# A change to a kernel

A Trainium2 kernel in raw Bass. Each change is traced through the code before it is run; then its result is given, and at the end why.

## The inputs

The reference program's inputs, by name, type and shape:

~~~text
x: float32 [32, 128, 256]
ctx_1024: float32 [32, 128, 256]
fside_1x16xSxS2_0: float32 [1, 16, 128, 128]
mask_BxS2_bk0: bool [32, 128]
g_xattn: float32 [1]
g_ffn: float32 [1]
L0_xattn_q_w: float32 [256, 256]
L0_xattn_q_b: float32 [256]
L0_xattn_k_w: float32 [256, 256]
L0_xattn_k_b: float32 [256]
L0_xattn_v_w: float32 [256, 256]
L0_xattn_v_b: float32 [256]
L0_xattn_o_w: float32 [256, 256]
L0_xattn_o_b: float32 [256]
L0_ffn_router_w: float32 [8, 256]
L0_ffn_expert_bias: float32 [8]
L0_ffn_w1: float32 [8, 512, 256]
L0_ffn_w3: float32 [8, 512, 256]
L0_ffn_w2: float32 [8, 256, 512]
L0_ffn_sw1: float32 [2, 512, 256]
L0_ffn_sw3: float32 [2, 512, 256]
L0_ffn_sw2: float32 [2, 256, 512]
~~~

## The kernel

This version passes the check below. Parts that the changes do not touch are left out, as marked.

~~~python
from contextlib import ExitStack
import concourse.bass as bass
from concourse import mybir
ALU = mybir.AluOpType
ACT = mybir.ActivationFunctionType
AX = mybir.AxisListType
F32 = mybir.dt.float32
F16 = mybir.dt.float16
BF16 = mybir.dt.bfloat16
I32 = mybir.dt.int32
U8 = mybir.dt.uint8
P = 128
B, S, D = 32, 128, 256
NH, HD = 16, 16
E, NSH, HID = 8, 2, 512
C = D // P
KC = HID // P
NPAIR = B // 2
QUAD = 4
NQ = NH // QUAD
SLOT_TILES = 72
HALF = B // 2
CHUNK = 1024
NCHUNK = 3 * (NSH + E)
PRE_CHUNKS = 0
# ... lines 26 to 33 stand in the diff
MAX_CLAMP = 60000.0
ROW_MASK, ROW_MAX = 64, 96
def build(nc, x, ctxT, bias_q, bias_t, mask, maskT, g_att, g_ffn, attw, qkb, vb, ob,
          rw, eb, wall, out):
    es = ExitStack()
    with es:
        def sb(name, shape, dt):
            return es.enter_context(nc.sbuf_tensor(name, shape, dt))
        def sem(name):
            return es.enter_context(nc.semaphore(name))
        xs = sb("xs", [P, B, D], F32)
# ... lines 45 to 56 stand in the diff
        rwh = sb("rwh", [P, C, E], F16)
        rwl = sb("rwl", [P, C, E], F16)
        ebr = sb("ebr", [P, E], F32)
        WBYTES = NCHUNK * CHUNK * 4
        ATT_AT = (PRE_CHUNKS + ATT_CHUNKS) * CHUNK * 4
# ... lines 62 to 83 left out
        QS = [carve([NH, 2 * S], F16, 2) for _ in range(2)]
        KS = [carve([NH, 2 * S], F16, 2) for _ in range(2)]
        prob_all = carve([4 * QUAD, S], F32, 4)
        prob = [prob_all[:, QUAD * k:QUAD * k + QUAD, :] for k in range(4)]
        prob_lo = [carve([QUAD, S], F16, 2) for _ in range(4)]
        xn = carve([2, D], F32, 4)
        xnh = carve([C, 2, S], F16, 2)
        xnl = carve([C, 2, S], F16, 2)
        cf = [carve([C, 2, S], F32, 4) for _ in range(2)]
        ch = carve([C, 2, S], F16, 2)
        cl = carve([C, 2, S], F16, 2)
# ... lines 95 to 109 left out
        qkbias = carve([4], F32, 4)
        vbr = carve([D], F32, 4)
        obr = carve([D], F32, 4)
        nmask = carve([B], F32, 4)
        mraw = carve([B], U8, 1)
        mrow_raw = carve([S], U8, 1)
        mrow16 = carve([S], F16, 2)
        cursor[0] = WBYTES
        rows = [carve([D], F32, 4) for _ in range(2)]
# ... lines 119 to 140 left out
        pb = [es.enter_context(nc.psum_tensor(f"bank{i}", [P, 512], F32)) for i in range(8)]
# ... lines 142 to 145 left out
        m_scr = nc.dram_tensor("m_scr", (B, S), F16).ap()
        xslots = nc.dram_tensor("xslots", (SLOT_TILES * P, D), F32).ap()
        yslots = nc.dram_tensor("yslots", (SLOT_TILES * P, D), F32).ap()
        ysv = yslots.rearrange("(t p) d -> t p d", p=P)
        x_in = [sem(f"x_in{q}") for q in range(4)]
        const_in = sem("const_in")
        const_rows = sem("const_rows")
        idents = sem("idents")
        stage_in = [sem("stage_in0"), sem("stage_in1")]
        stage_hi = sem("stage_hi")
        stage_lo = sem("stage_lo")
        setup_dve = sem("setup_dve")
# ... lines 158 to 167 stand in the diff
        xh_ready = sem("xh_ready")
        xl_ready = sem("xl_ready")
        ch_ready = sem("ch_ready")
        cl_ready = sem("cl_ready")
        q_mm = sem("q_mm")
        k_mm = sem("k_mm")
        v_mm = sem("v_mm")
# ... lines 175 to 204 left out
        x1_ready = sem("x1_ready")
# ... lines 206 to 208 left out
        def flat(a):
            return a.rearrange("p a b -> p (a b)")
# ... lines 211 to 213 left out
        def front_parts(k):
            if k < 2:
                return awh_f[:, bass.ts(k, CHUNK)], awl_f[:, bass.ts(k, CHUNK)]
            if k < 4:
                return bq_f[:, bass.ts(k - 2, CHUNK)], None
            return bth_f[:, bass.ts(k - 4, CHUNK)], btl_f[:, bass.ts(k - 4, CHUNK)]
        def weight_parts(w):
            return (wparts[:, bass.ds(w * (2 * CHUNK), CHUNK)],
                    wparts[:, bass.ds(w * (2 * CHUNK) + CHUNK, CHUNK)])
        def lows(n):
            return (n if n <= 2 else 2 if n <= 4 else n - 2) if isinstance(n, int) else n - 2
        def act_high(act, k, slot, dst):
            act.wait_ge(stage_in[slot], k)
            nc.scalar.activation(dst, stage[:, slot, :], ACT.Copy).then_inc(stage_hi, 1)
        def pool_low(pool, n, slot, hi, lo):
            pool.wait_ge(stage_hi, n)
            nc.gpsimd.tensor_tensor(lo, stage[:, slot, :], hi, ALU.subtract).then_inc(stage_lo, 1)
# ... lines 231 to 238 left out
        def known(i):
            return isinstance(i, int)
        def before(i, n):
            return i >= n if known(i) else True
        def upto(i, n):
            return i <= n if known(i) else True
        R1, RE, R2 = B, B + HALF, B + HALF + SLOT_TILES
# ... lines 246 to 249 left out
        rows_made = sem("rows_made")
        rows_in = [sem("rows_in0"), sem("rows_in1")]
        tr_mm = sem("tr_mm")
# ... lines 253 to 260 left out
        dve_passed = sem("dve_passed")
# ... lines 262 to 274 left out
        y_out = [sem("y_out0"), sem("y_out1")]
        gathered = [sem("gathered0"), sem("gathered1")]
# ... lines 277 to 286 stand in the diff
            sect = sect or section(r)
            return {"1": 2 * (r - R1) + 1, "E": r - RE + UE, "2": 2 * (r - R2) + 1 + U2}[sect]
        def steps(r, sect):
# ... lines 290 to 305 left out
        def _(sp):
            def wait_stage_slot(n):
                sp.wait_ge(stage_hi, n - 1)
                sp.sem_inc(sp_passed, 1)
                sp.wait_ge(stage_lo, lows(n - 1))
# ... lines 311 to 339 stand in the diff
                    sp.dma_start(scr[p].rearrange("s (c p) t -> p s c t", p=P), parts).then_inc(sent, 16)
            def stack(i, p):
                if before(i, 2):
                    sp.wait_ge(st_mm, 8 * i - 8)
                for scr, dst, sent, arrived, order in ((q_scr, QS[p], q_out, qs_in[p], (0, 0, 1)),
                                                       (k_scr, KS[p], k_out, ks_in[p], (0, 1, 0))):
                    sp.wait_ge(sent, 16 * i + 16)
                    for j, part in enumerate(order):
                        sp.dma_start(dst[HD * j:HD * j + HD],
                                     scr[p, part].rearrange("(h d) t -> d h t", d=HD)).then_inc(arrived, 16)
                row = m_scr[bass.ds(2 * i, 2), :].rearrange("b t -> (b t)").partition_broadcast(NH)
                sp.dma_start(KS[p][ROW_MASK:ROW_MASK + 1], row.unsqueeze(0)).then_inc(ks_in[p], 16)
# ... lines 352 to 359 stand in the diff
            def body(i, p, k):
                if upto(i, NPAIR - 3):
                    sp.wait_ge(ch_ready, i + 1)
                    sp.wait_ge(cl_ready, i + 1)
# ... lines 364 to 370 left out
                wait_stage_slot(FRONT + PRE_CHUNKS + i)
                load_stage(p, wall[bass.ds(i + PRE_CHUNKS, 1)].rearrange("a p n -> (a p) n"))
            pair_loop(sp, body)
# ... lines 374 to 380 stand in the diff
            def load_rows(t, p):
                sp.wait_ge(tr_mm, t + RE - 1)
                sp.dma_start(rows[p], xsv[bass.ds(t, 1)].rearrange("a p d -> (a p) d")).then_inc(rows_in[p], 16)
            with sp.Fori(0, SLOT_TILES // 2) as k:
# ... lines 385 to 394 left out
            sp.wait_ge(res_out, 16 * B)
        @block.gpsimd
        def _(pool):
            nc.gpsimd.memset(ident[:, :], 0.0).then_inc(idents, 1)
            nc.gpsimd.memset(ident16[:, :], 0.0).then_inc(idents, 1)
            pool.wait_ge(idents, 2)
            nc.gpsimd.affine_select(out=ident[:, :], in_=ident[:, :], compare_op=ALU.not_equal, fill=1.0,
# ... lines 402 to 428 stand in the diff
                for b in range(2):
                    nc.gpsimd.tensor_copy(vh[p][:, b, :, HD], nmask[:, bass.ds(2 * i + b, 1)].to_broadcast([P, NH])).then_inc(vmask_ready, 1)
            def add_output_bias(i):
                pool.wait_ge(xn_ready, 2 * i + 2)
# ... lines 433 to 440 stand in the diff
                    context_low(i + 1, 1 - p)
                add_output_bias(i)
                if upto(i, NPAIR - 2):
# ... lines 444 to 449 stand in the diff
            nc.gpsimd.memset(ones, 1.0).then_inc(route_const, 1)
            nc.gpsimd.iota(iota_e, [[1, E]], base=0, channel_multiplier=0,
                           allow_small_or_imprecise_dtypes=True).then_inc(route_const, 1)
            nc.gpsimd.iota(iota_t, [[1, SLOT_TILES]], base=0, channel_multiplier=0,
                           allow_small_or_imprecise_dtypes=True).then_inc(route_const, 1)
# ... lines 455 to 466 stand in the diff
                nc.gpsimd.tensor_copy(slot_idx[p], slots[:, :, bass.ds(j, 1)].rearrange("p s a -> p (s a)"))\
                    .then_inc(idx_ready, 1)
                pool.wait_ge(idx_ready, n + 1)
                pool.sem_inc(pool_passed, 1)
            def scatter(j, p, used):
                pool.wait_ge(srow_made, j + 1)
                indices(j, j, p, scattered, used)
                for s in range(2):
# ... lines 475 to 485 stand in the diff
                if known(half) and half < 1:
# ... lines 487 to 496 left out
            gather(2, HALF, 0, 1)
            with pool.Fori(2, HALF) as k:
                gather(2 * k - 1, k, 1, k - 1)
                gather(2 * k, k + HALF - 1, 0, k)
# ... lines 501 to 516 stand in the diff
                    act.wait_ge(v_mm, i)
                nc.scalar.activation(ch.rearrange("p c b t -> p (c b t)"), cf[p].rearrange("p c b t -> p (c b t)"),
                                     ACT.Copy).then_inc(ch_ready, 1)
            def xn_high(i):
                act.wait_ge(xt_mm, i + 1)
                if before(i, 1):
                    act.wait_ge(q_mm, i)
                nc.scalar.activation(xnh, psT[:, :].rearrange("p (b c t) -> p c b t", b=2, c=C),
                                     ACT.Copy).then_inc(xh_ready, 1)
            def qk_high(i):
                for ps, parts, col, mm, sent, ready in ((psQ, qp, 0, q_mm, q_out, qh_ready),
                                                        (psK, kp, 2, k_mm, k_out, kh_ready)):
                    act.wait_ge(mm, i + 1)
                    if before(i, 1):
                        act.wait_ge(sent, 16 * i)
                    for m in range(C):
                        nc.scalar.activation(parts[:, 0, m, :], ps[:, bass.ts(m, 2 * S)], ACT.Identity,
                                             bias=qkbias[:, col + m:col + m + 1]).then_inc(ready, 1)
# ... lines 535 to 541 left out
            def max_row(i, b):
# ... lines 543 to 545 left out
                nc.scalar.activation(mrow[0:NH, b, :], psC[0:NH, 384:512], ACT.Copy, scale=-1.0).then_inc(mrow_ready, 1)
            def out_high(i):
                act.wait_ge(ot_mm, i + 1)
# ... lines 549 to 559 stand in the diff
                    out_high(i - 1)
# ... lines 561 to 566 stand in the diff
                    v_high(i + 1, 1 - p)
                for n in range(8):
                    act.wait_ge(st_mm, 8 * i + n + 1)
                    if before(i, 1) or n >= 4:
                        act.wait_ge(pv_mm, 8 * i + n - 3)
                    nc.scalar.activation(flat(prob[n % 4]), pb[6 + n % 2][:, :], ACT.Exp).then_inc(prob_ready, 1)
# ... lines 573 to 577 left out
            act.wait_ge(x1_ready, B)
            def split_high(r, p, sect=None):
                act.wait_ge(tr_mm, r + 1)
                if not (known(r) and r < 2):
                    if (sect or section(r - 2)) == "R":
                        act.wait_ge(router_mm, r - 1)
# ... lines 584 to 610 stand in the diff
            def copy_y(t, p, k):
                act.wait_ge(y_mm, t + UE + 1)
                if not (known(k) and k < 1):
                    act.wait_ge(y_out[p], 16 * k)
                nc.scalar.activation(ysb[p], pb[1 + 5 * p][:, 0:D], ACT.Copy).then_inc(y_copied, 1)
                act.wait_ge(y_copied, t + 1)
                act.dma_start(ysv[bass.ds(t, 1)].rearrange("a p d -> (a p) d"), ysb[p]).then_inc(y_out[p], 16)
            def body(r, p, sect, prev, nxt, k):
                for u, first_unit, last in steps(r, sect):
                    q = p if sect == "E" else 1 - first_unit
                    act.wait_ge(h1_mm, u + 1)
                    if not (known(u) and u < 2):
                        act.wait_ge(hid_ready, u - 1)
# ... lines 624 to 629 stand in the diff
        @block.tensor
        def _(pe):
            mm = nc.tensor.matmul
            def transpose_xn(i):
                pe.wait_ge(xn_ready, 2 * i + 2)
                if before(i, 1):
                    pe.wait_ge(xl_ready, i)
                if before(i, 2):
                    pe.wait_ge(onl_ready, i - 1)
                for b in range(2):
                    for c in range(C):
                        k = b * C + c
                        last = nc.tensor.transpose(psT[:, bass.ts(k, P)], xn[:, b, bass.ts(c, P)], ident[:, :])
                last.then_inc(xt_mm, 1)
            def project_qk(ps, j, act_h, act_l, done):
                for m in range(C):
                    for c in range(C):
                        for w, a in ((awh, act_h), (awh, act_l), (awl, act_h)):
                            last = mm(ps[:, bass.ts(m, 2 * S)], w[:, j, c, bass.ts(m, P)],
# ... lines 649 to 652 left out
            def project(i):
                pe.wait_ge(xl_ready, i + 1)
                if before(i, 1):
                    pe.wait_ge(v32_ready, i)
                project_qk(psQ, 0, xnh, xnl, q_mm)
                pe.wait_ge(cl_ready, i + 1)
                if before(i, 3):
                    pe.wait_ge(x1_ready, 2 * i - 4)
                project_qk(psK, 1, ch, cl, k_mm)
                pe.wait_ge(ql_ready, 2 * i + 2)
                for b in range(2):
                    for c in range(C):
                        for a, w in ((ch, awh), (cl, awh), (ch, awl)):
                            last = mm(psQ[:, bass.ts(b, D)], a[:, c, b, :], w[:, 2, c, :],
                                      start=(c == 0 and a is ch and w is awh),
                                      stop=(c == C - 1 and w is awl))
                last.then_inc(v_mm, 1)
# ... lines 670 to 708 left out
            def values(i, p, n):
# ... lines 710 to 718 left out
                for h in range(QUAD):
# ... lines 720 to 723 left out
                    last = mm(o, prob_lo[n % 4][:, h, :], vh[p][:, b, hh, :], start=False, stop=True)
                last.then_inc(pv_mm, 1)
            def transpose_out(i):
                pe.wait_ge(on_ready, 2 * i + 2)
                pe.wait_ge(xl_ready, min(i + 2, NPAIR) if known(i) else i + 2)
                for k in range(2 * C):
                    last = nc.tensor.transpose(psT[:, bass.ts(k, P)], on.rearrange("p b d -> p (b d)")[:, bass.ts(k, P)],
                                               ident[:, :])
                last.then_inc(ot_mm, 1)
            def project_out(i):
                pe.wait_ge(onl_ready, i + 1)
                pe.wait_ge(kl_ready, min(2 * i + 6, 2 * NPAIR) if known(i) else 2 * i + 6)
                for b in range(2):
                    for c in range(C):
                        for a, w in ((onh, awh), (onl, awh), (onh, awl)):
                            last = mm(psK[:, bass.ts(b, D)], a[:, b * C + c, :], w[:, 3, c, :],
                                      start=(c == 0 and a is onh and w is awh),
# ... lines 741 to 750 stand in the diff
                    transpose_out(i - 1)
                scores(i, p, 1, k)
                transpose_max(i, 0)
                if upto(i, NPAIR - 2):
# ... lines 755 to 766 left out
            transpose_out(NPAIR - 1)
            project_out(NPAIR - 1)
            pe.wait_ge(x1_ready, B)
# ... lines 770 to 777 stand in the diff
                    last = nc.tensor.transpose(pb[7 * p][:, bass.ts(c, P)], rows[p][:, bass.ts(c, P)], ident[:, :])
                last.then_inc(tr_mm, 1)
            def router(r, p):
# ... lines 781 to 783 left out
                for c in range(C):
                    for a, w in ((xh[p], rwh), (xl[p], rwh), (xh[p], rwl)):
                        last = mm(pb[2 + p][:, 0:E], a[:, c, :], w[:, c, :],
# ... lines 787 to 844 left out
            def body(r, p, sect, prev, nxt, k):
# ... lines 846 to 852 left out
                for j, (u, first, last) in enumerate(steps(r, sect)):
# ... lines 854 to 870 left out
                    elif prev == "E":
                        wait_y_bank(r - 1, None if known(r) else sect)
                        before_at = at_of[0] if p else at_of[-1] if sect == "E" else at_of[1]
                        down(u - 1, 1 - q, 1 - p, before_at, True, True)
                    elif prev is not None:
                        down(u - 1, 1 - q, 1 - p, shared2, False, True)
            moe_loop(pe, body)
            down(UTOT - 1, 1, 1, shared2, False, True)
# ... lines 879 to 919 stand in the diff
                                ALU.subtract).then_inc(xl_ready, 1)
# ... lines 921 to 966 left out
            def out_low(i):
                dve.wait_ge(onh_ready, i + 1)
                V.tensor_tensor(flat(onl), psT[:, :], flat(onh), ALU.subtract).then_inc(onl_ready, 1)
            def residual(i):
                dve.wait_ge(o_mm, i + 1)
                dve.wait_ge(xb_ready, 2 * i + 2)
                for b in range(2):
# ... lines 974 to 984 stand in the diff
                    out_low(i - 1)
                maxima(i, 1)
                if upto(i, NPAIR - 2):
                    xn_low(i + 1)
                    qk_low(i + 1)
# ... lines 990 to 997 stand in the diff
                normalise_heads(i, 0)
# ... lines 999 to 1003 left out
            residual(NPAIR - 1)
            dve.wait_ge(x1_ready, B)
            def row(j):
                return xs[:, bass.ds(j, 1), :].rearrange("p a d -> p (a d)")
# ... lines 1008 to 1029 stand in the diff
            lg = rt[:, 0]
            def logits(r, p):
# ... lines 1032 to 1054 stand in the diff
            def link(ins):
                step[0] += 1
                ins.then_inc(route, 1)
# ... lines 1058 to 1062 left out
            src = lg
            for k in range(2):
# ... lines 1065 to 1072 left out
                if k == 0:
                    link(V.scalar_tensor_tensor(out=rt[:, 4], in0=hot, scalar=-3.0e38, in1=lg, op0=ALU.mult, op1=ALU.add))
                    src = rt[:, 4]
# ... lines 1076 to 1116 left out
            link(V.tensor_scalar(te_s, te_s, float(3 * 2 * CHUNK), None, ALU.mult))
            assert link(V.tensor_copy(te, te_s)) == ROUTE_STEPS
            dve.wait_ge(exp_ready, 1)
            link(V.tensor_scalar(sm[:, 8], sm[:, 5], 1.0, None, ALU.add))
# ... lines 1121 to 1129 stand in the diff
                make_rows(srow[p], j, srow_made)
            def combine(n, j, p, half):
                dve.wait_ge(gathered[p], 32 * (half + 1))
                V.scalar_tensor_tensor(out=row(j), in0=yg[p][:, 0, :], scalar=sm[:, 10, bass.ds(j, 1)], in1=row(j),
                                       op0=ALU.mult, op1=ALU.add).then_inc(comb_a, 1)
                dve.wait_ge(comb_a, n + 1)
                V.scalar_tensor_tensor(out=row(j), in0=yg[p][:, 1, :], scalar=sm[:, 11, bass.ds(j, 1)], in1=row(j),
                                       op0=ALU.mult, op1=ALU.add).then_inc(comb_b, 1)
# ... lines 1138 to 1144 stand in the diff
                for j, (u, first, last) in enumerate(steps(r, sect)):
                    q = p if sect == "E" else j
# ... lines 1147 to 1194 left out
    wall = np.stack([chunked(transposed(w)) for w in (w1, w3, w2)], axis=1).reshape(NCHUNK, P, CHUNK)
# ... lines 1196 to 1199 left out
    mask = a["mask_BxS2_bk0"]
# ... lines 1201 to 1223 left out
~~~

## The check

Each version is built for the chip and then run in the instruction-level simulator with its race detector on. The run must end, and the outputs must be finite and agree with the reference within bounds. A version can fail by a data race, a semaphore race, a deadlock, NaN or inf, wrong values, a read of memory that it has not written, or a refusal by the build. The simulator fills memory that was never written with NaN and refuses most reads of bytes that still belong to an earlier tile. The race detector takes semaphore waits and drains, with what follows from them, as order. Queue order serves between TensorE's matmuls and transposes, except in the row-tile case below; on another engine it does not order a compute instruction's write after an earlier compute instruction's read, whatever the distance. It also counts as data races, when nothing orders them, two engines on one PSUM bank and 32-partition quadrant, reads included; two matmuls from different row tiles of one tiling mode into one bank and quadrant; and two Pool instructions in which different Q7 cores both read or both write the same 16 partitions, the cores being counted from each operand's start partition. A wait on an engine's compute instruction covers its earlier compute instructions. Most reads of SBUF or PSUM bytes last written under another tensor's name are refused, padding included.

## Change 1, to the kernel above

~~~diff
--- before.py
+++ after.py
@@ -26,8 +26,9 @@
 ATT_CHUNKS = NPAIR
 EPS = 1e-5
 FRONT = 6
-ZERO_ROWS = 8
-ZERO_DMAS = SLOT_TILES // ZERO_ROWS
+ZERO_DMAS = NPAIR - 4
+ZERO_ROWS = SLOT_TILES // ZERO_DMAS
+LATE_CHUNKS = NCHUNK - NPAIR
 CONSTS = 9
 PICK_STEP, EXP_STEP, RANK_STEP, ROUTE_STEPS = 14, 15, 43, 54
 MASK_Q, MASK_K = 60000.0, -60000.0
@@ -45,12 +46,14 @@
         stage = sb("stage", [P, 2, CHUNK], F32)
         ident = sb("ident", [P, P], F32)
         ident16 = sb("ident16", [P, P], F16)
-        stats = sb("stats", [P, 2, 6], F32)
-        mv = sb("mv", [P, 2, 2], F32)
+        stats = sb("stats", [P, B, 6], F32)
+        ln_tmp = sb("ln_tmp", [P, 2, B], F32)
+        zeros = sb("zeros", [P, D], F32)
         mean = sb("mean", [P, B], F32)
         rstd = sb("rstd", [P, B], F32)
         var_eps = sb("var_eps", [P, B], F32)
         std = sb("std", [P, B], F32)
+        nmr = sb("nmr", [P, B], F32)
         gates = sb("gates", [P, 2], F32)
         graw = sb("graw", [P, 2], F32)
         rw_f = sb("rw_f", [P, C, E], F32)
@@ -158,10 +161,12 @@
         setup_act = sem("setup_act")
         mask_out = sem("mask_out")
         zero_out = sem("zero_out")
+        zeroed = sem("zeroed")
         stats_done = sem("stats_done")
-        aggr_done = sem("aggr_done")
+        ln_step = sem("ln_step")
+        ln_var = sem("ln_var")
+        ln_std = sem("ln_std")
         ln_ready = sem("ln_ready")
-        std_ready = sem("std_ready")
         ctx_in = [sem("ctx_in0"), sem("ctx_in1")]
         xn_ready = sem("xn_ready")
         xt_mm = sem("xt_mm")
@@ -277,10 +282,8 @@
         comb_a = sem("comb_a")
         comb_b = sem("comb_b")
         res_out = sem("res_out")
-        mv_ready = sem("mv_ready")
-        var_ready = sem("var_ready")
-        ln2_std = sem("ln2_std")
-        ln2_rstd = sem("ln2_rstd")
+        router_rows = sem("router_rows")
+        LN_GROUPS = ((0, 8), (8, B - 8))
         def section(r):
             return "R" if r < R1 else "1" if r < RE else "E" if r < R2 else "2"
         def last_unit(r, sect=None):
@@ -311,29 +314,29 @@
             def load_stage(slot, src):
                 sp.dma_start(stage[:, slot, :], src).then_inc(stage_in[slot], 16)
             xv = x.rearrange("b s d -> s b d")
-            sp.dma_start(xs[:, 0:8, :], xv[:, 0:8, :]).then_inc(x_in[0], 16)
-            for dst, src in ((graw[:, 0:1], g_att.partition_broadcast(P)), (graw[:, 1:2], g_ffn.partition_broadcast(P)),
-                             (qkbias, qkb), (vbr, vb.partition_broadcast(P)), (obr, ob.partition_broadcast(P)),
-                             (mraw, maskT), (mrow_raw[0:B, :], mask),
-                             (rw_f[:, :, :], rw.rearrange("(c p) e -> p c e", p=P)), (ebr[:, :], eb.partition_broadcast(P))):
-                sp.dma_start(dst, src).then_inc(const_in, 16)
+            def load_x(q):
+                sp.dma_start(xs[:, 8 * q:8 * q + 8, :], xv[:, 8 * q:8 * q + 8, :]).then_inc(x_in[q], 16)
+            cv = ctxT.rearrange("(c p) t -> p c t", p=P)
+            def load_ctx(i, p):
+                sp.dma_start(cf[p].rearrange("p c b t -> p c (b t)"),
+                             cv[:, :, bass.ds(i * (2 * S), 2 * S)]).then_inc(ctx_in[p], 16)
             def front_src(k):
                 if k < 2:
                     return attw[k]
                 return (bias_q if k < 4 else bias_t)[k % 2]
-            for k in range(FRONT + PRE_CHUNKS):
-                if k >= 2:
-                    wait_stage_slot(k)
-                load_stage(k % 2, front_src(k) if k < FRONT else wall[k - FRONT])
-                if 1 <= k < 4:
-                    sp.dma_start(xs[:, 8 * k:8 * k + 8, :], xv[:, 8 * k:8 * k + 8, :]).then_inc(x_in[k], 16)
+            load_x(0)
+            load_stage(0, front_src(0))
+            load_stage(1, front_src(1))
+            load_ctx(0, 0)
+            load_ctx(1, 1)
             sp.wait_ge(setup_dve, 1)
             sp.dma_start(m_scr, mrow16[0:B, :]).then_inc(mask_out, 16)
+            for k in range(2, FRONT):
+                wait_stage_slot(k)
+                load_stage(k % 2, front_src(k))
+                if k < 5:
+                    load_x(k - 1)
             sp.wait_ge(mask_out, 16)
-            cv = ctxT.rearrange("(c p) t -> p c t", p=P)
-            def load_ctx(i, p):
-                sp.dma_start(cf[p].rearrange("p c b t -> p c (b t)"),
-                             cv[:, :, bass.ds(i * (2 * S), 2 * S)]).then_inc(ctx_in[p], 16)
             def parts_out(i, p):
                 for scr, parts, ready, sent in ((q_scr, qp, ql_ready, q_out), (k_scr, kp, kl_ready, k_out)):
                     sp.wait_ge(ready, 2 * i + 2)
@@ -352,8 +355,7 @@
             def max_row(i, p, b):
                 sp.wait_ge(mrow_ready, 2 * i + b + 1)
                 sp.dma_start(QS[p][ROW_MAX:ROW_MAX + 1, :, b * S:b * S + S], mrow[0:NH, b, :]).then_inc(m_in[b], 16)
-            load_ctx(0, 0)
-            load_ctx(1, 1)
+            sp.wait_ge(zeroed, 5)
             sp.wait_ge(const_rows, 2)
             parts_out(0, 0)
             stack(0, 0)
@@ -374,7 +376,6 @@
             for w in range(PRE_CHUNKS + ATT_CHUNKS, NCHUNK):
                 wait_stage_slot(FRONT + w)
                 load_stage(w % 2, wall[w])
-            sp.wait_ge(zero_out, 16 * ZERO_DMAS)
             for s in range(2):
                 sp.wait_ge(scattered[s], 16 * B)
             xsv = xslots.rearrange("(t p) d -> t p d", p=P)
@@ -402,27 +403,22 @@
                                     base=0, pattern=[[-1, P]], channel_multiplier=1).then_inc(idents, 1)
             nc.gpsimd.affine_select(out=ident16[:, :], in_=ident16[:, :], compare_op=ALU.not_equal, fill=1.0,
                                     base=0, pattern=[[-1, P]], channel_multiplier=1).then_inc(idents, 1)
-            zsrc = flat(prob_all)
-            nc.gpsimd.memset(zsrc, 0.0).then_inc(idents, 1)
-            pool.wait_ge(idents, 5)
-            zv = xslots.rearrange("(n p r) d -> n p (r d)", p=P, r=ZERO_ROWS)
-            for n in range(SLOT_TILES // ZERO_ROWS):
-                pool.dma_start(zv[n], zsrc).then_inc(zero_out, 16)
-            for t in QS + KS:
-                last = nc.gpsimd.memset(flat(t).bitcast(F32), 0.0)
+            for t in KS:
+                nc.gpsimd.memset(flat(t), 1.0).then_inc(const_rows, 1)
             for t in vl:
-                last = nc.gpsimd.memset(t.rearrange("p b h e -> p (b h e)"), 0.0)
-            last.then_inc(idents, 1)
+                nc.gpsimd.memset(t.rearrange("p b h e -> p (b h e)"), 0.0).then_inc(const_rows, 1)
+            def context_low(i, p):
+                pool.wait_ge(ch_ready, i + 1)
+                if before(i, 1):
+                    pool.wait_ge(v_mm, i)
+                nc.gpsimd.tensor_tensor(cl.rearrange("p c b t -> p (c b t)"), cf[p].rearrange("p c b t -> p (c b t)"),
+                                        ch.rearrange("p c b t -> p (c b t)"), ALU.subtract).then_inc(cl_ready, 1)
             for k in range(FRONT + PRE_CHUNKS):
                 hi, lo = front_parts(k) if k < FRONT else weight_parts(k - FRONT)
                 if lo is not None:
                     pool_low(pool, k + 1, k % 2, hi, lo)
-            def context_low(i, p):
-                pool.wait_ge(ch_ready, i + 1)
-                if before(i, 1):
-                    pool.wait_ge(v_mm, i)
-                nc.gpsimd.tensor_tensor(cl.rearrange("p c b t -> p (c b t)"), cf[p].rearrange("p c b t -> p (c b t)"),
-                                        ch.rearrange("p c b t -> p (c b t)"), ALU.subtract).then_inc(cl_ready, 1)
+                if k == 1:
+                    context_low(0, 0)
             def mask_columns(i, p):
                 if before(i, 2):
                     pool.wait_ge(pv_mm, 8 * i - 8)
@@ -433,8 +429,12 @@
                 for b in range(2):
                     xb = xs[:, bass.ds(2 * i + b, 1), :].rearrange("p a d -> p (a d)")
                     nc.gpsimd.tensor_tensor(xb, xb, obr, ALU.add).then_inc(xb_ready, 1)
-            pool.wait_ge(setup_dve, 4)
-            context_low(0, 0)
+            pool.wait_ge(setup_dve, 6)
+            zv = xslots.rearrange("(n p r) d -> n p r d", p=P, r=ZERO_ROWS)
+            pool.wait_ge(zeroed, 1)
+            def zero_slots(n):
+                pool.dma_start(zv[bass.ds(n, 1)].rearrange("n p r d -> (n p) r d"),
+                               zeros[:, :].unsqueeze(1).to_broadcast([P, ZERO_ROWS, D])).then_inc(zero_out, 16)
             mask_columns(0, 0)
             def body(i, p, k):
                 if upto(i, NPAIR - 2):
@@ -444,6 +444,11 @@
                     mask_columns(i + 1, 1 - p)
                 hi, lo = weight_parts(i + PRE_CHUNKS)
                 pool_low(pool, FRONT + PRE_CHUNKS + i + 1, p, hi, lo)
+                if not known(i):
+                    if p == 0:
+                        zero_slots(2 * k - 2)
+                    else:
+                        zero_slots(2 * k - 1)
             pair_loop(pool, body)
             pool.wait_ge(x1_ready, B)
             nc.gpsimd.memset(tri, 1.0).then_inc(route_const, 1)
@@ -455,12 +460,8 @@
             pool.wait_ge(route_const, 4)
             nc.gpsimd.affine_select(out=tri, in_=tri, compare_op=ALU.is_gt, fill=0.0, base=0,
                                     pattern=[[1, P]], channel_multiplier=-1).then_inc(route_const, 1)
-            first = PRE_CHUNKS + ATT_CHUNKS
-            with pool.Fori(0, (NCHUNK - first) // 2) as k:
-                for q in range(2):
-                    hi, lo = weight_parts(2 * k + (first + q))
-                    pool_low(pool, 2 * k + (FRONT + first + q + 1), q, hi, lo)
             pool.wait_ge(route, ROUTE_STEPS)
+            pool.wait_ge(zero_out, 16 * ZERO_DMAS)
             def indices(n, j, p, users, used):
                 if used is not None:
                     pool.wait_ge(users[p], used)
@@ -475,11 +476,24 @@
                     nc.gpsimd.indirect_dma_start(
                         xslots, bass.IndirectOffsetOnAxis(ap=slot_idx[p][:, s:s + 1], axis=0),
                         srow[p], None).then_inc(scattered[p], 16)
+            def late_chunk(m, p):
+                hi, lo = weight_parts(m + ATT_CHUNKS)
+                pool_low(pool, m + (FRONT + ATT_CHUNKS + 1), p, hi, lo)
+            late_chunk(0, 0)
             scatter(0, 0, None)
             scatter(1, 1, None)
-            with pool.Fori(1, B // 2) as k:
-                scatter(2 * k, 0, 32 * k)
-                scatter(2 * k + 1, 1, 32 * k)
+            late_chunk(1, 1)
+            scatter(2, 0, 32)
+            scatter(3, 1, 32)
+            with pool.Fori(1, LATE_CHUNKS // 2) as k:
+                late_chunk(2 * k, 0)
+                scatter(4 * k, 0, 64 * k)
+                scatter(4 * k + 1, 1, 64 * k)
+                late_chunk(2 * k + 1, 1)
+                scatter(4 * k + 2, 0, 64 * k + 32)
+                scatter(4 * k + 3, 1, 64 * k + 32)
+            for j in range(2 * LATE_CHUNKS, B):
+                scatter(j, j % 2, 32 * (j // 2))
             for s in range(2):
                 pool.wait_ge(y_out[s], 16 * (SLOT_TILES // 2))
             def gather(n, j, p, half):
@@ -501,16 +515,14 @@
             gather(B - 1, B - 1, 1, HALF - 1)
         @block.scalar
         def _(act):
+            for dst, src in ((graw[:, 0:1], g_att.partition_broadcast(P)), (graw[:, 1:2], g_ffn.partition_broadcast(P)),
+                             (mrow_raw[0:B, :], mask), (qkbias, qkb), (mraw, maskT),
+                             (vbr, vb.partition_broadcast(P)), (obr, ob.partition_broadcast(P)),
+                             (rw_f[:, :, :], rw.rearrange("(c p) e -> p c e", p=P)), (ebr[:, :], eb.partition_broadcast(P))):
+                act.dma_start(dst, src).then_inc(const_in, 16)
             act.wait_ge(const_in, 16 * CONSTS)
             nc.scalar.activation(gates[:, :], graw[:, :], ACT.Tanh).then_inc(setup_act, 1)
             nc.scalar.activation(rwh[:, :, :], rw_f[:, :, :], ACT.Copy).then_inc(setup_act, 1)
-            for k in range(FRONT + PRE_CHUNKS):
-                hi, lo = front_parts(k) if k < FRONT else weight_parts(k - FRONT)
-                if k == 0:
-                    act.wait_ge(setup_dve, 6)
-                act_high(act, 16 * (k // 2 + 1), k % 2, hi)
-            act.wait_ge(mv_ready, 2 * B)
-            nc.scalar.activation(std[:, :], var_eps[:, :], ACT.Sqrt).then_inc(std_ready, 1)
             def context_high(i, p, k):
                 act.wait_ge(ctx_in[p], 16 * (k + 1))
                 if before(i, 1):
@@ -549,11 +561,32 @@
                 if before(i, 1):
                     act.wait_ge(o_mm, i)
                 nc.scalar.activation(flat(onh), psT[:, :], ACT.Copy).then_inc(onh_ready, 1)
-            act.wait_ge(zero_out, 16 * ZERO_DMAS)
-            context_high(0, 0, 0)
-            xn_high(0)
-            qk_high(0)
+            def take_roots(n, at, count):
+                act.wait_ge(ln_var, n)
+                nc.scalar.activation(std[:, at:at + count], var_eps[:, at:at + count], ACT.Sqrt).then_inc(ln_std, 1)
+            def normalise(i, group):
+                act.wait_ge(ln_ready, group)
+                if before(i, 1):
+                    act.wait_ge(xt_mm, i)
+                for b in range(2):
+                    nc.scalar.activation(xn[:, b, :], xs[:, bass.ds(2 * i + b, 1), :].rearrange("p a d -> p (a d)"),
+                                         ACT.Identity, bias=nmr[:, bass.ds(2 * i + b, 1)],
+                                         scale=rstd[:, bass.ds(2 * i + b, 1)]).then_inc(xn_ready, 1)
+            for k in range(FRONT + PRE_CHUNKS):
+                hi, lo = front_parts(k) if k < FRONT else weight_parts(k - FRONT)
+                if k == 0:
+                    act.wait_ge(setup_dve, 3)
+                act_high(act, 16 * (k // 2 + 1), k % 2, hi)
+                if k == 0:
+                    take_roots(1, *LN_GROUPS[0])
+                    normalise(0, 1)
+                if k == 1:
+                    context_high(0, 0, 0)
+                    xn_high(0)
+                    qk_high(0)
+                    normalise(1, 1)
             v_high(0, 0)
+            take_roots(2, *LN_GROUPS[1])
             context_high(1, 1, 0)
             def body(i, p, k):
                 if before(i, 1):
@@ -561,6 +594,9 @@
                 max_row(i, 0)
                 if upto(i, NPAIR - 2):
                     xn_high(i + 1)
+                if upto(i, NPAIR - 3):
+                    normalise(i + 2, 2)
+                if upto(i, NPAIR - 2):
                     qk_high(i + 1)
                 max_row(i, 1)
                 if upto(i, NPAIR - 2):
@@ -584,27 +620,22 @@
                     else:
                         act.wait_ge(h3_mm, last_unit(r - 2, sect) + 1)
                 nc.scalar.activation(flat(xh[p]), pb[7 * p][:, 0:D], ACT.Copy).then_inc(th_ready, 1)
-            def router_std(r):
-                act.wait_ge(var_ready, r + 1)
-                nc.scalar.activation(std[:, bass.ds(r, 1)], var_eps[:, bass.ds(r, 1)], ACT.Sqrt).then_inc(ln2_std, 1)
-            router_std(0)
-            for r in range(2):
-                router_std(r + 1)
-                split_high(r, r % 2)
-            first = PRE_CHUNKS + ATT_CHUNKS
-            turns = (NCHUNK - first) // 2
-            assert first % 2 == 0 and 2 + 4 * turns <= B - 1
-            with act.Fori(0, turns) as k:
-                for q in range(4):
-                    router_std(4 * k + q + 3)
-                    split_high(4 * k + q + 2, q % 2, "R")
-                    if q % 2:
-                        act_high(act, 16 * ((FRONT + first) // 2 + 1) + 16 * k, q // 2,
-                                 weight_parts(2 * k + first + q // 2)[0])
-            for r in range(2 + 4 * turns, B):
-                if r < B - 1:
-                    router_std(r + 1)
-                split_high(r, r % 2)
+            def write_rows(r, p):
+                if not (known(r) and r < 2):
+                    act.wait_ge(tr_mm, r - 1)
+                nc.scalar.activation(rows[p], xs[:, bass.ds(r, 1), :].rearrange("p a d -> p (a d)"), ACT.Identity,
+                                     bias=nmr[:, bass.ds(r, 1)], scale=rstd[:, bass.ds(r, 1)]).then_inc(router_rows, 1)
+            take_roots(3, 0, B)
+            act.wait_ge(ln_ready, 3)
+            write_rows(0, 0)
+            write_rows(1, 1)
+            split_high(0, 0)
+            with act.Fori(1, B // 2) as k:
+                write_rows(2 * k, 0)
+                split_high(2 * k - 1, 1, "R")
+                write_rows(2 * k + 1, 1)
+                split_high(2 * k, 0, "R")
+            split_high(B - 1, 1)
             act.wait_ge(route, EXP_STEP)
             nc.scalar.activation(sm[:, 5, :], sm[:, 4, :], ACT.Exp).then_inc(exp_ready, 1)
             split_high(R1, 0)
@@ -624,6 +655,9 @@
                     nc.scalar.activation(sil[q], pb[2 + 2 * q][:, :], ACT.Silu).then_inc(sil_ready, 1)
                     if last and nxt is not None:
                         split_high(r + 1, 1 - p, None if known(r) else sect)
+                    if sect == "1" and last and not (known(r) and r - R1 >= LATE_CHUNKS):
+                        act_high(act, 16 * ((FRONT + ATT_CHUNKS) // 2 + 1) + 16 * k, p,
+                                 weight_parts(r + (ATT_CHUNKS - R1))[0])
                     if first_unit and prev == "E":
                         copy_y(r - 1 - RE, 1 - p, (r - 1 - RE) // 2 if known(r) else k if p else k - 1)
             moe_loop(act, body)
@@ -741,10 +775,12 @@
                                       stop=(c == C - 1 and w is awl))
                 last.then_inc(o_mm, 1)
             pe.wait_ge(idents, 4)
+            transpose_xn(0)
+            pe.wait_ge(stage_hi, 2)
+            pe.wait_ge(stage_lo, 2)
+            project(0)
             pe.wait_ge(stage_hi, FRONT)
             pe.wait_ge(stage_lo, lows(FRONT))
-            transpose_xn(0)
-            project(0)
             def body(i, p, k):
                 scores(i, p, 0, k)
                 if before(i, 1):
@@ -770,8 +806,10 @@
             def transpose_rows(r, p, sect, half):
                 if sect == "E":
                     pe.wait_ge(rows_in[p], 16 * (half + 1))
+                elif sect == "R":
+                    pe.wait_ge(router_rows, r + 1)
                 else:
-                    pe.wait_ge(rows_made, r + 1 if sect != "2" else r + 1 - R2 + RE)
+                    pe.wait_ge(rows_made, r + 1 - R1 if sect == "1" else r + 1 - R2 + HALF)
                 if not (known(r) and r < 2):
                     pe.wait_ge(tl_ready, r - 1)
                 for c in range(C):
@@ -879,41 +917,50 @@
         @block.vector
         def _(dve):
             V = nc.vector
+            V.memset(zeros[:, :], 0.0).then_inc(zeroed, 1)
+            for p in range(2):
+                V.memset(flat(QS[p]).bitcast(F32), 0.0).then_inc(zeroed, 1)
+                dve.wait_ge(zeroed, 2 * p + 2)
+                V.memset(flat(QS[p])[ROW_MASK:ROW_MASK + 1, :], MASK_Q).then_inc(zeroed, 1)
             dve.wait_ge(const_in, 16 * CONSTS)
-            dve.wait_ge(idents, 6)
-            for p in range(2):
-                V.memset(flat(QS[p])[ROW_MASK:ROW_MASK + 1, :], MASK_Q)
-                V.memset(flat(KS[p])[ROW_MAX:ROW_MAX + 1, :], 1.0).then_inc(const_rows, 1)
             V.tensor_scalar(mrow16[0:B, :], mrow_raw[0:B, :], MASK_K, None, ALU.mult).then_inc(setup_dve, 1)
-            dve.wait_ge(setup_act, 2)
-            V.tensor_tensor(rwl[:, :, :], rw_f[:, :, :], rwh[:, :, :], ALU.subtract).then_inc(setup_dve, 1)
-            V.tensor_scalar(nmask, mraw, -1.0, 1.0, ALU.mult, ALU.add).then_inc(setup_dve, 1)
-            V.tensor_scalar(obr, obr, gates[:, 0:1], None, ALU.mult).then_inc(setup_dve, 1)
             dve.wait_ge(stage_in[0], 16)
             V.tensor_scalar(stage[:, 0, 0:C * D], stage[:, 0, 0:C * D], HD ** -0.5, None, ALU.mult).then_inc(setup_dve, 1)
             V.tensor_scalar(qkbias[:, 0:C], qkbias[:, 0:C], HD ** -0.5, None, ALU.mult).then_inc(setup_dve, 1)
-            for q in range(4):
+            ln_count = [0]
+            def ln_link(*steps):
+                for ins in steps:
+                    ins.then_inc(ln_step, 1)
+                ln_count[0] += len(steps)
+                dve.wait_ge(ln_step, ln_count[0])
+            def ln_variances(at, count):
+                a = slice(at, at + count)
+                mu, d, m2 = mean[:, a], ln_tmp[:, 0, a], ln_tmp[:, 1, a]
+                ln_link(V.tensor_tensor(mu, stats[:, a, 1], stats[:, a, 4], ALU.add),
+                        V.tensor_tensor(d, stats[:, a, 1], stats[:, a, 4], ALU.subtract),
+                        V.tensor_tensor(m2, stats[:, a, 2], stats[:, a, 5], ALU.add))
+                ln_link(V.tensor_scalar(mu, mu, 0.5, None, ALU.mult), V.tensor_tensor(d, d, d, ALU.mult))
+                ln_link(V.scalar_tensor_tensor(out=m2, in0=d, scalar=D / 4, in1=m2, op0=ALU.mult, op1=ALU.add))
+                V.tensor_scalar(var_eps[:, a], m2, 1.0 / D, EPS, ALU.mult, ALU.add).then_inc(ln_var, 1)
+            def ln_scales(n, at, count):
+                a = slice(at, at + count)
+                dve.wait_ge(ln_std, n)
+                ln_link(V.reciprocal(rstd[:, a], std[:, a]))
+                V.scalar_tensor_tensor(out=nmr[:, a], in0=mean[:, a], scalar=-1.0, in1=rstd[:, a],
+                                       op0=ALU.mult, op1=ALU.mult).then_inc(ln_ready, 1)
+            def x_stats(q):
                 dve.wait_ge(x_in[q], 16)
                 with dve.Fori(8 * q, 8 * q + 8) as j:
-                    V.bn_stats(stats[:, 0, :], xs[:, bass.ds(j, 1), :].rearrange("p a d -> p (a d)")).then_inc(stats_done, 1)
-                    dve.wait_ge(stats_done, j + 1)
-                    dve.sem_inc(dve_passed, 1)
-                    V.bn_aggr(mv[:, 0, :], stats[:, 0, :]).then_inc(aggr_done, 1)
-                    dve.wait_ge(aggr_done, j + 1)
-                    V.tensor_copy(mean[:, bass.ds(j, 1)], mv[:, 0, 0:1]).then_inc(mv_ready, 1)
-                    V.tensor_scalar(var_eps[:, bass.ds(j, 1)], mv[:, 0, 1:2], EPS, None, ALU.add).then_inc(mv_ready, 1)
-                    dve.wait_ge(mv_ready, 2 * j + 2)
-            dve.wait_ge(std_ready, 1)
-            V.reciprocal(rstd[:, :], std[:, :]).then_inc(ln_ready, 1)
-            dve.wait_ge(ln_ready, 1)
-            def normalise(i):
-                for b in range(2):
-                    j = 2 * i + b
-                    if before(i, 1):
-                        dve.wait_ge(xt_mm, i)
-                    V.tensor_scalar(xn[:, b, :], xs[:, bass.ds(j, 1), :].rearrange("p a d -> p (a d)"),
-                                    mean[:, bass.ds(j, 1)], rstd[:, bass.ds(j, 1)],
-                                    ALU.subtract, ALU.mult).then_inc(xn_ready, 1)
+                    V.bn_stats(stats[:, bass.ds(j, 1), :].rearrange("p a s -> p (a s)"),
+                               xs[:, bass.ds(j, 1), :].rearrange("p a d -> p (a d)")).then_inc(stats_done, 1)
+            x_stats(0)
+            dve.wait_ge(stats_done, 8)
+            ln_variances(*LN_GROUPS[0])
+            V.tensor_scalar(nmask, mraw, -1.0, 1.0, ALU.mult, ALU.add).then_inc(setup_dve, 1)
+            dve.wait_ge(setup_act, 2)
+            V.tensor_scalar(obr, obr, gates[:, 0:1], None, ALU.mult).then_inc(setup_dve, 1)
+            V.tensor_tensor(rwl[:, :, :], rw_f[:, :, :], rwh[:, :, :], ALU.subtract).then_inc(setup_dve, 1)
+            ln_scales(1, *LN_GROUPS[0])
             def xn_low(i):
                 dve.wait_ge(xh_ready, i + 1)
                 V.tensor_tensor(xnl, psT[:, :].rearrange("p (b c t) -> p c b t", b=2, c=C), xnh,
@@ -974,11 +1021,18 @@
                     xb = xs[:, bass.ds(2 * i + b, 1), :].rearrange("p a d -> p (a d)")
                     V.scalar_tensor_tensor(out=xb, in0=psK[:, bass.ts(b, D)], scalar=gates[:, 0:1], in1=xb,
                                            op0=ALU.mult, op1=ALU.add).then_inc(x1_ready, 1)
-            normalise(0)
+                for b in range(2):
+                    dve.wait_ge(x1_ready, 2 * i + b + 1)
+                    V.bn_stats(stats[:, bass.ds(2 * i + b, 1), :].rearrange("p a s -> p (a s)"),
+                               xs[:, bass.ds(2 * i + b, 1), :].rearrange("p a d -> p (a d)")).then_inc(stats_done, 1)
             xn_low(0)
             qk_low(0)
             v_parts(0, 0)
-            normalise(1)
+            for q in range(1, 4):
+                x_stats(q)
+            dve.wait_ge(stats_done, B)
+            ln_variances(*LN_GROUPS[1])
+            ln_scales(2, *LN_GROUPS[1])
             def body(i, p, k):
                 maxima(i, 0)
                 if before(i, 1):
@@ -990,8 +1044,6 @@
                     v_parts(i + 1, 1 - p)
                 if before(i, 1):
                     residual(i - 1)
-                if upto(i, NPAIR - 3):
-                    normalise(i + 2)
                 for n in range(4):
                     prob_low(i, n)
                 prob_low(i, 4)
@@ -1008,22 +1060,6 @@
             def make_rows(dst, j, made):
                 V.tensor_scalar(dst, row(j), mean[:, bass.ds(j, 1)], rstd[:, bass.ds(j, 1)],
                                 ALU.subtract, ALU.mult).then_inc(made, 1)
-            def ln2_stats(j, p):
-                V.bn_stats(stats[:, p, :], row(j)).then_inc(stats_done, 1)
-                dve.wait_ge(stats_done, B + j + 1)
-                dve.sem_inc(dve_passed, 1)
-                V.bn_aggr(mv[:, p, :], stats[:, p, :]).then_inc(aggr_done, 1)
-                dve.wait_ge(aggr_done, B + j + 1)
-                V.tensor_scalar(var_eps[:, bass.ds(j, 1)], mv[:, p, 1:2], EPS, None, ALU.add).then_inc(var_ready, 1)
-                V.tensor_copy(mean[:, bass.ds(j, 1)], mv[:, p, 0:1]).then_inc(mv_ready, 1)
-            def ln2_rows(j, p):
-                dve.wait_ge(ln2_std, j + 1)
-                V.reciprocal(rstd[:, bass.ds(j, 1)], std[:, bass.ds(j, 1)]).then_inc(ln2_rstd, 1)
-                dve.wait_ge(ln2_rstd, j + 1)
-                dve.wait_ge(mv_ready, 2 * B + j + 1)
-                if not (known(j) and j < 2):
-                    dve.wait_ge(tr_mm, j - 1)
-                make_rows(rows[p], j, rows_made)
             def split_low(r, p):
                 dve.wait_ge(th_ready, r + 1)
                 V.tensor_tensor(flat(xl[p]), pb[7 * p][:, 0:D], flat(xh[p]), ALU.subtract).then_inc(tl_ready, 1)
@@ -1032,23 +1068,18 @@
                 dve.wait_ge(router_mm, r + 1)
                 V.tensor_tensor(lg[:, bass.ds(r, 1), :].rearrange("p a e -> p (a e)"), pb[2 + p][:, 0:E], ebr[:, :],
                                 ALU.add).then_inc(logit_ready, 1)
-            def router_tile(r, p, more):
-                if more >= 1:
-                    ln2_rows(r + 1, 1 - p)
-                if more >= 2:
-                    ln2_stats(r + 2, p)
-                split_low(r, p)
-                logits(r, p)
-            ln2_stats(0, 0)
-            ln2_stats(1, 1)
-            ln2_rows(0, 0)
-            router_tile(0, 0, 2)
-            router_tile(1, 1, 2)
-            with dve.Fori(1, B // 2 - 1) as k:
-                router_tile(2 * k, 0, 2)
-                router_tile(2 * k + 1, 1, 2)
-            router_tile(B - 2, 0, 1)
-            router_tile(B - 1, 1, 0)
+            def shared_rows(r, p, j):
+                dve.wait_ge(tr_mm, r - 1)
+                make_rows(rows[p], j, rows_made)
+            dve.wait_ge(stats_done, 2 * B)
+            ln_variances(0, B)
+            ln_scales(3, 0, B)
+            with dve.Fori(0, B // 2) as k:
+                for p in range(2):
+                    split_low(2 * k + p, p)
+                    logits(2 * k + p, p)
+            dve.wait_ge(ln_ready, 3)
+            shared_rows(R1, 0, 0)
             dve.wait_ge(logit_ready, B)
             dve.wait_ge(route_const, 5)
             step = [0]
@@ -1121,9 +1152,6 @@
             link(V.reciprocal(sm[:, 9], sm[:, 8]))
             link(V.tensor_scalar(sm[:, 10], sm[:, 9], gates[:, 1:2], None, ALU.mult))
             link(V.tensor_tensor(sm[:, 11], sm[:, 10], sm[:, 5], ALU.mult))
-            def shared_rows(r, p, j):
-                dve.wait_ge(tr_mm, r - 1)
-                make_rows(rows[p], j, rows_made)
             def scatter_rows(j, p, half):
                 if not (known(half) and half < 1):
                     dve.wait_ge(scattered[p], 32 * half)
@@ -1138,7 +1166,6 @@
             def add_shared(j, p):
                 V.scalar_tensor_tensor(out=row(j), in0=pb[1 + 5 * p][:, 0:D], scalar=gates[:, 1:2], in1=row(j),
                                        op0=ALU.mult, op1=ALU.add).then_inc(y_added, 1)
-            shared_rows(R1, 0, 0)
             shared_rows(R1 + 1, 1, 1)
             split_low(R1, 0)
             def body(r, p, sect, prev, nxt, k):
~~~

### Trace

1. Hunks in order.
- Constants: ZERO_DMAS = 16-4 = 12, ZERO_ROWS = 72//12 = 6, LATE_CHUNKS = 30-16 = 14.
- SBUF: `stats` [P,32,6], new `ln_tmp`, `zeros`, `nmr`; `mv` goes.
- Semaphores: `zeroed`, `ln_step`, `ln_var`, `ln_std`, `router_rows` come; the aggregate ones go.
- SP: new start order, `zeroed` wait, `zero_out` wait dropped.
- Pool: KS is set to 1.0, `vl` to 0; `zero_slots` in the pair loop; late chunks between scatters.
- ACT: constant DMAs, `take_roots`, `normalise`, `write_rows`, late `act_high` in section 1.
- PE: earlier `project(0)`, `router_rows` wait, new `rows_made` offsets.
- DVE: QS memsets, batched layer norm, `bn_stats` in `residual`, simpler router loop.

2. QS and KS. DVE counts `zeroed`: zeros 1, QS0 2, wait 2, mask row 3, QS1 4, wait 4, mask row 5. SP waits 5 and `const_rows` 2 before `stack(0, 0)`. Pool's increments run KS0, KS1, then `vl`, so 2 means both KS. Does KS = 1.0 in idle rows change scores? DMAs fill rows 0-47 and 64; QS is 0 in rows 48-63, 65-95 and 97-127, so those products are 0; row 96 must be 1 as before.

3. The removed DVE wait `idents, 6` also ordered the `vl` memset before DVE's writes. `v_parts(0,0)` consumes `v_mm`, which PE issues after `cl_ready` 1; Pool raises that in `context_low(0, 0)`, behind the `vl` memsets, so they are covered. `prob_all` loses its memset, yet each `prob` quarter is written whole by the Exp activation.

4. Startup cycle? ACT issues nine DMAs, waits 144, runs Tanh and Copy (`setup_act` 2). DVE raises `setup_dve` 1 (mrow16), 2 (stage), 3 (qkbias); ACT waits 3, takes chunk 0. DVE has posted `ln_var` 1 before waiting `setup_act` 2, so `take_roots(1)` proceeds, then `ln_ready` 1, `xn_ready` 2. PE transposes and ACT takes chunk 1. `context_high` gives `ch_ready`, Pool `cl_ready` 1; PE has `stage_hi` 2, `stage_lo` 2, and `project(0)` runs with DVE's `xn_low` and `qk_low`. Nothing here needs SP past its context loads, which it issues right after chunk 1; the mask DMA behind them needs `setup_dve` 1. SP k=2 needs hi 1, lo 1; k=4 needs hi 3, lo 2; k=5 needs hi 4, lo 2. All arrive. `x_in[3]` is loaded at k=4, before `take_roots(2)` needs it.

5. `setup_dve` goes on: nmask 4, obr 5, rwl 6; Pool waits 6 before reading nmask or obr. PE reads the bias tiles only after `stage_hi` 6.

6. Layer norm arithmetic. Halves have 128 elements; mean is the half sum; the correction is d²·128·128/256 = 64·d² = D/4·d². Divided by D plus EPS, correct. Does DVE read its own results unguarded? `ln_link` waits 3, 5, 6, then reciprocal 7, before each dependent read. For group 3, reuse of `ln_tmp` and `var_eps` follows `ln_std` 2, which follows `ln_var` 2. `mean` was last read by the `nmr` instruction of `ln_ready` 2; ACT waited on it, and the attention chain returns to DVE.

7. `normalise(i+2)` writes the one `xn`. At i=0 it waits `xt_mm` 2, which `xn_high(1)` already met; at i=13 it waits 15 for pair 15. Pool adds obr to the rows after `xn_ready`, hence after ACT's read. Might that overlap DVE's `x_stats`? Rows 0-7 precede `ln_ready` 1; a Pool add for i≥4 needs `xn_ready` 10, after `ln_ready` 2 and `stats_done` 32. Closed.

8. `residual` waits `x1_ready` 2i+b+1 before each `bn_stats`, a real read-after-write wait. Each rewritten `stats` row had been read by linked instructions. The total is 64 = 2B, matching the wait.

9. Zeroing. The pair-loop helper is unprinted; its peeling is inferred from `before(i, 2)` and `upto(i, NPAIR - 3)`: symbolic i 2..13, k 1..6. `2*k-2`, `2*k-1` then give 0..11. 12·128·6 = 9216 = 72·128 rows. Pool waits `zero_out` 192 before any scatter, so SP's dropped wait is replaced through `scattered`. The repeated-row source is a legal DMA read: the Trainium skill, on DMA, lets a source repeat.

10. Router. ACT writes rows 0, 1, splits 0; at k=1 writes row 2 after `tr_mm` 1, splits 1 after `tr_mm` 2, writes row 3 after 2, splits 2; at k=15 row 31 waits 30. PE needs `router_rows` r+1, always issued earlier. Slot reuse is `tr_mm` r-1 for tile r-2. DVE's `shared_rows(R1, 0, 0)` waits `tr_mm` 31, so tile 30 left rows[0]; R1+1 waits 32. Rows made: R1 waits 1, R2 waits 17 after 16 shared rows. The unprinted callers must pass "1" for R1; those lines are not visible.

11. Late chunks. Chunk n=22+m, slot m%2. SP needs hi 21+m and lo 19+m; the Pool low of m-2 gives lo 20+(m-2)+1 = 19+m. Pool does low m after ACT's high m (hi 23+m), then scatters 2m and 2m+1. ACT waits stage_in 192+16k, m=0: slot loads before are 11, so the 12th is 192; k=6 gives 288, the 18th load, chunk 34 or 35. Correct if k counts pairs from 0 in the section; the MoE loop helper is unprinted.

12. Scatter counts: j=4k waits 64k, j=4k+2 waits 64k+32; j=28 waits 448. The last loop trip is k=6, j=27, m=13. A cycle? DVE's rows 2m need scatters 2m-2 and so ACT's high m-1, which follows tile m-1's Silu and the split of the next tile; neither needs scatter rows of tile m. No cycle in printed lines.

13. Do experts read weights too early? The E transposes need `rows_in`; SP issues those after `scattered` 512 in both slots, and the last Pool scatters follow low 13, which waited hi 36. With Pool's `idx_ready` wait, on a copy after low 13, ahead of those scatters, PE is thereby ordered after all weights. Any PE weight wait in omitted lines cannot be judged. The attention arena is overwritten only after ACT and Pool saw `x1_ready` 32.

14. New operands: ACT takes [P,1] bias and scale from `nmr` and `rstd`; both are written before `ln_ready`. SBUF grows about 2.1 KB; the total cannot be formed.

15. Weighing: no printed line fails. The riskiest new access is PE's expert read of late chunks written during section 1, closed by `sp.wait_ge(scattered[s], 16 * B)` behind Pool's interleaved order with its `idx_ready` wait before each scatter. The remaining risk sits in omitted callers of `transpose_rows` and in the loop helper's k. The forecast is a pass.

Verdict before the run: it passes the check (chance of passing: 77 in 100).

### Result

The version passed the check.

## Why change 1 passed

A near version deadlocked:

~~~text
DeadlockException: Deadlock detected!
simulate(): machine quiescent with 47 timeline(s) still parked — deadlock:
  core 0 I-1001: parked on SemWait { wait: SyncWait { sync_type: semaphore, id: 130, ant_name: Some("k_mm"), wait_mode: sem_ge_imm, wait_value: Some(1), wait_reg: None }, receive_overhead_ns: 8 }
  core 0 I-1919: parked on SemWait { wait: SyncWait { sync_type: semaphore, id: 128, ant_name: Some("cl_ready"), wait_mode: sem_ge_imm, wait_value: Some(1), wait_reg: None }, receive_overhead_ns: 29 }
~~~

From that version to this one:

~~~diff
--- before.py
+++ after.py
@@ -408,14 +408,16 @@
             for t in vl:
                 nc.gpsimd.memset(t.rearrange("p b h e -> p (b h e)"), 0.0).then_inc(const_rows, 1)
+            def context_low(i, p):
+                pool.wait_ge(ch_ready, i + 1)
+                if before(i, 1):
+                    pool.wait_ge(v_mm, i)
+                nc.gpsimd.tensor_tensor(cl.rearrange("p c b t -> p (c b t)"), cf[p].rearrange("p c b t -> p (c b t)"),
+                                        ch.rearrange("p c b t -> p (c b t)"), ALU.subtract).then_inc(cl_ready, 1)
             for k in range(FRONT + PRE_CHUNKS):
                 hi, lo = front_parts(k) if k < FRONT else weight_parts(k - FRONT)
                 if lo is not None:
                     pool_low(pool, k + 1, k % 2, hi, lo)
-            def context_low(i, p):
-                pool.wait_ge(ch_ready, i + 1)
-                if before(i, 1):
-                    pool.wait_ge(v_mm, i)
-                nc.gpsimd.tensor_tensor(cl.rearrange("p c b t -> p (c b t)"), cf[p].rearrange("p c b t -> p (c b t)"),
-                                        ch.rearrange("p c b t -> p (c b t)"), ALU.subtract).then_inc(cl_ready, 1)
+                if k == 1:
+                    context_low(0, 0)
             def mask_columns(i, p):
                 if before(i, 2):
@@ -434,5 +436,4 @@
                 pool.dma_start(zv[bass.ds(n, 1)].rearrange("n p r d -> (n p) r d"),
                                zeros[:, :].unsqueeze(1).to_broadcast([P, ZERO_ROWS, D])).then_inc(zero_out, 16)
-            context_low(0, 0)
             mask_columns(0, 0)
             def body(i, p, k):
~~~

The place most easily broken is startup. ACT runs chunks 0 and 1, then `qk_high(0)`, before chunks 2 to 5. `qk_high(0)` waits for `k_mm` 1. PE's `project(0)` waits `cl_ready` 1 before its K product. Only Pool's `context_low(0, 0)` raises `cl_ready`. In the passing version it stands under `if k == 1:`, after two lows that need `stage_hi` 1 and 2, which ACT has already raised.

In the near version `context_low(0, 0)` followed the whole low loop. Chunks 2 and 3 have no low part, so Pool's next step is `pool_low` for k=4, which waits `stage_hi` 5. ACT holds `stage_hi` at 2 until `k_mm` arrives. The cycle is ACT on `k_mm`, PE on `cl_ready`, Pool on `stage_hi`.

The message shows I-1001 parked on `k_mm` 1 and I-1919 parked on `cl_ready` 1, likely ACT and PE; it prints no engine names and no Pool wait. Moving the helper and its call breaks the cycle. The rule comes from the code: an in-order stream that waits cannot reach the later instruction that would release it. A chip run of the near version was not run; the same unsatisfiable waits would hang it, as the Trainium skill on debugging hangs describes.

The trace in hindsight. The forecast was right. Step 4 decided it: it walked the startup and took "Pool cl_ready 1" after `ch_ready`, but did not quote `if k == 1:` or note that Pool's k=4 low waits `stage_hi` 5, the point that separates the two versions. Step 15 named the late weight chunks as riskiest instead. Step 3 rested on the omitted `v_parts`, step 9 on the unprinted pair loop, and steps 10, 11 and 13 on unprinted callers, the MoE loop helper and any omitted PE weight waits. The pass settles these for the simulated run: no deadlock, race or wrong value came from them.

To carry over. When an engine's chunk loop is split so that another product is computed midway, walk every engine's queue up to that product, and check that no helper it needs stands behind a wait on the loop's later chunks.
